# Causal low-rank attention with rotary parts, followed by gated expert layers

A Trainium2 kernel in raw Bass, and a series of changes to it. Each change is traced through the code, then its result is given.

The prologue builds constants and the modulation rows; `stage_attend`, `stage_route` and `stage_experts` then do attention, routing and the expert layers, each engine running its own queue with semaphores between queues. In `stage_attend` a loop of 66 slots handles four groups of four heads. The tensor engine writes query-by-key scores into a ring of three PSUM banks (5 to 7) and raises `c_rp`; the vector engine reduces each to row maxima and raises `c_rd`, which frees the bank. Once per group the maxima are folded, transposed, copied to `L.mr` and moved by DMA into row `MROW` of `L.q2`, signalled by `c_row{g}`. Two slots later `scores` recomputes the products with keys on the partitions, the scalar engine exponentiates them into `L.pt`, gpsimd zeroes later keys, and `values` accumulates into bank 4, whose row `HD` per head is the sum of weights used by `normalise`.

## The inputs

The reference program's inputs, by name, type and shape:

~~~text
L0_attn_x: float32 [8, 1024, 256]
L0_attn_W_kv: float32 [256, 64]
L0_attn_g_kv: float32 [64]
L0_attn_W_kdec: float32 [64, 256]
L0_attn_W_vdec: float32 [64, 256]
L0_attn_W_q: float32 [256, 128]
L0_attn_W_qdec: float32 [128, 256]
L0_attn_W_krope: float32 [256, 512]
L0_attn_W_qrope: float32 [128, 512]
L0_attn_W_o: float32 [256, 256]
L0_ffn_Wm: float32 [256, 256]
L0_ffn_bm: float32 [256]
L0_ffn_expert_emb: float32 [32, 16]
L0_ffn_W1: float32 [16, 32, 128]
L0_ffn_b1: float32 [16, 128]
L0_ffn_W2: float32 [16, 128, 32]
L0_ffn_b2: float32 [16, 32]
L0_ffn_Wo: float32 [256, 256]
L0_ffn_bo: float32 [256]
L0_c: float32 [8, 256]
L0_wmod: float32 [256, 1536]
~~~

## The kernel

This version passes the check below. Parts that the changes do not touch are left out, as marked.

~~~python
from contextlib import ExitStack
import numpy as np
import concourse.bass as bass
from concourse import mybir
F32 = mybir.dt.float32
F32R = mybir.dt.float32r
BF16 = mybir.dt.bfloat16
ALU = mybir.AluOpType
ACT = mybir.ActivationFunctionType
AX = mybir.AxisListType
P = 128
B, T, C = 8, 1024, 256
NT = T // P
CH = C // P
NH, HD, RD = 16, 16, 32
QD = HD + RD
KVR, QR = 64, 128
HG = 4
NG = NH // HG
HP = 64
NP = NH // 2
MROW = QD
VW = 32
SCALE = float(QD) ** -0.5
NEG = -1e38
PTS = 6
FH, FD, NE, FI = 8, 32, 16, 128
XS = 3 * FD + 2
EPS_RMS, EPS_LN = 1e-6, 1e-5
HALF = 512
def rope_tables():
# ... lines 32 to 35 left out
    lay = lambda a: np.ascontiguousarray(np.tile(a.T, (HG, 1))).astype(np.float32)
    return lay(np.cos(e)), lay(np.sin(e) * sign)
class Names:
    pass
def build(nc, dram):
    L = Names()
# ... lines 42 to 60 left out
    L.cvec = dram["cvec"]
    L.wmod = dram["wmod"]
    L.cos_t = dram["cos_t"]
    L.sin_t = dram["sin_t"]
    L.out = dram["out"]
    root = ExitStack()
    def sb(name, shape, dt=F32, ctx=None):
        return (ctx or root).enter_context(nc.sbuf_tensor(name, shape, dt))
    def sem(name):
        return root.enter_context(nc.semaphore(name))
    with root:
        L.mod_dram = nc.dram_tensor("mod_rows", [B, 6, C], F32, kind="Internal").ap()
        L.gt_dram = nc.dram_tensor("gate_rows", [FH * NE, T], F32, kind="Internal").ap()
        L.ident = sb("ident", [P, P])
        L.identb = sb("identb", [P, P], BF16)
        L.maskb = sb("maskb", [P, P], BF16)
        L.sum4 = sb("sum4", [P, FD])
        L.ones64 = sb("ones64", [KVR, 1])
        L.wqs = sb("wqs", [P, CH, QR])
        L.wkvs = sb("wkvs", [P, CH, KVR])
        L.wkr = sb("wkr", [P, CH, NH * RD])
        L.wqr = sb("wqr", [QR, NH * RD])
        L.wqc = sb("wqc", [QR, NH * HD])
        L.wkvd = sb("wkvd", [KVR, 2, C])
        L.neg1 = sb("neg1", [1, P])
        L.gkv = sb("gkv", [KVR, 1])
        L.wos = sb("wos", [P, CH, C])
        L.wms = sb("wms", [P, CH, C])
        L.wfs = sb("wfs", [P, CH, C])
        L.embd = sb("embd", [P, 4 * NE])
        L.w1s = sb("w1s", [XS, NE, FI], F32R)
        L.w2s = sb("w2s", [P, NE, FD])
        L.b2c = sb("b2c", [P, 4])
        L.bmc = sb("bmc", [P, CH])
        L.bor = sb("bor", [P, C])
        L.cos = sb("cos", [P, T])
        L.sin = sb("sin", [P, T])
        L.rank = sb("rank", [P, NE])
        L.mhalf = sb("mhalf", [P, NT])
        L.xs = sb("xs", [P, NT, C])
# ... lines 101 to 108 left out
        L.ps = root.enter_context(nc.psum_tensor("ps", [P, 8, HALF], F32))
        def bank(n, k=1):
            return L.ps[:, n:n + k, :].rearrange("p b c -> p (b c)")
        L.s_w = sem("s_w")
        L.s_wd = sem("s_wd")
        L.s_ws = sem("s_ws")
        L.s_wm = sem("s_wm")
        L.s_c = sem("s_c")
        L.s_pv = sem("s_pv")
        L.s_pp = sem("s_pp")
# ... lines 119 to 129 left out
        def clear(eng, names):
            for n in names:
                eng.sem_clear(L.S[n])
# ... lines 133 to 188 left out
def prologue(nc, e):
    with ExitStack() as ctx:
        def sb(name, shape, dt=F32):
            return ctx.enter_context(nc.sbuf_tensor(name, shape, dt))
# ... lines 193 to 221 left out
        with nc.Block() as block:
            @block.sync
            def _(sp):
                for dst, src in loads:
                    sp.dma_start(dst, src).then_inc(e.s_w, 16)
                sp.wait_ge(e.s_c, 1)
                for k in range(4):
                    sp.dma_start(e.embd[FD * k:FD * k + FD, NE * k:NE * k + NE], e.emb).then_inc(e.s_wd, 16)
                sp.wait_ge(e.s_pv, 2)
                sp.dma_start(e.w1s[0:32, :, :].bitcast(F32), w1h[0:32, :, :].bitcast(F32)).then_inc(e.s_ws, 16)
                sp.dma_start(e.w1s[32:64, :, :].bitcast(F32), w1l[32:64, :, :].bitcast(F32)).then_inc(e.s_ws, 16)
                sp.dma_start(e.w1s[64:97, :, :].bitcast(F32), w1h[64:97, :, :].bitcast(F32)).then_inc(e.s_ws, 16)
                sp.dma_start(e.w1s[97:98, :, :].bitcast(F32), w1l[97:98, :, :].bitcast(F32)).then_inc(e.s_ws, 16)
                sp.wait_ge(e.s_pv, 12)
                sp.dma_start(e.mod_dram.rearrange("b j c -> b (j c)"), mrow[:, :]).then_inc(e.s_wm, 16)
                sp.wait_ge(e.s_w, 16 * len(loads))
                sp.wait_ge(e.s_wd, 64)
                sp.wait_ge(e.s_ws, 64)
                sp.wait_ge(e.s_wm, 16)
            @block.gpsimd
            def _(g):
                g.memset(e.embd[:, :], 0.0).then_inc(e.s_c, 1)
                g.memset(e.ident[:, :], 0.0).then_inc(e.s_c, 1)
                g.memset(e.maskb[:, :], 0.0).then_inc(e.s_c, 1)
                g.memset(e.ones64[:, :], 1.0).then_inc(e.s_c, 1)
                g.memset(e.mhalf[:, :], -0.5).then_inc(e.s_c, 1)
                g.memset(e.neg1[:, :], -1.0).then_inc(e.s_c, 1)
                for k in range(NE):
                    g.memset(e.rank[:, k:k + 1], float(NE - k)).then_inc(e.s_c, 1)
                g.wait_ge(e.s_c, 3)
                g.affine_select(out=e.ident[:, :], in_=e.ident[:, :], compare_op=ALU.not_equal, fill=1.0,
                                base=0, pattern=[[-1, P]], channel_multiplier=1).then_inc(e.s_c, 1)
                g.affine_select(out=e.maskb[:, :], in_=e.maskb[:, :], compare_op=ALU.is_ge, fill=NEG,
                                base=0, pattern=[[-1, P]], channel_multiplier=1).then_inc(e.s_c, 1)
            consts = 6 + NE + 2
            @block.scalar
            def _(act):
                act.wait_ge(e.s_w, 16 * len(loads))
                nc.scalar.activation(cs_[:, :, :], ct_[:, :, :], ACT.Silu).then_inc(e.s_pa, 1)
            @block.tensor
            def _(pe):
                pe.wait_ge(e.s_pa, 1)
                for n in range(3):
                    for k in range(CH):
                        mm = pe.matmul(e.bank(n)[0:B, :], cs_[:, k, :], wmo[:, k, n * HALF:(n + 1) * HALF],
                                       start=(k == 0), stop=(k == CH - 1))
                mm.then_inc(e.s_pp, 1)
            @block.vector
            def _(v):
                v.wait_ge(e.s_w, 16 * len(loads))
                v.tensor_copy(w1h[:, :, :], w1t[:, :, :]).then_inc(e.s_pv, 1)
                v.wait_ge(e.s_pv, 1)
                v.tensor_tensor(w1l[:, :, :], w1t[:, :, :], w1h[:, :, :].bitcast(F32),
                                ALU.subtract).then_inc(e.s_pv, 1)
                v.tensor_scalar(e.wkvd[:, :, :], e.wkvd[:, :, :], e.gkv[:, 0:1], None, ALU.mult).then_inc(e.s_pv, 1)
                v.wait_ge(e.s_c, consts)
                v.tensor_copy(e.identb[:, :], e.ident[:, :]).then_inc(e.s_pv, 1)
                v.tensor_reduce(e.sum4[:, :], e.ident[:, :].rearrange("p (e o) -> p o e", o=FD), AX.X,
                                ALU.add).then_inc(e.s_pv, 1)
                v.wait_ge(e.s_pp, 1)
                m = mrow[:, :].rearrange("b (j c) -> b j c", c=C)
                v.tensor_copy(mrow[:, :], e.bank(0, 3)[0:B, :]).then_inc(e.s_pv, 1)
                v.wait_ge(e.s_pv, 6)
                v.tensor_scalar(m[:, 1::3, :], m[:, 1::3, :], 1.0, None, ALU.add).then_inc(e.s_pv, 1)
                ga = m[:, 2::3, :]
                v.tensor_scalar(g1[:, :, :], ga, -1.0, None, ALU.mult).then_inc(e.s_pv, 1)
                v.wait_ge(e.s_pv, 8)
                v.tensor_tensor(g2[:, :, :], ga, g1[:, :, :], ALU.max).then_inc(e.s_pv, 1)
                v.wait_ge(e.s_pv, 9)
                v.tensor_scalar(g1[:, :, :], ga, 0.0, 2.0, ALU.is_ge, ALU.mult).then_inc(e.s_pv, 1)
                v.tensor_scalar(g2[:, :, :], g2[:, :, :], 0.25, None, ALU.max).then_inc(e.s_pv, 1)
                v.wait_ge(e.s_pv, 11)
                v.scalar_tensor_tensor(out=ga, in0=g1[:, :, :], scalar=-1.0, in1=g2[:, :, :],
                                       op0=ALU.add, op1=ALU.mult).then_inc(e.s_pv, 1)
def load_next(sp, L, n):
    S = L.S
# ... lines 298 to 305 left out
def norm_stats(v, L):
    S = L.S
# ... lines 308 to 313 left out
    v.wait_ge(S["e_nst"], 2 * NT)
    v.tensor_scalar(L.vare[:, :], L.mv[:, :, 1], EPS_LN, None, ALU.add).then_inc(S["e_nst"], 1)
def norm_power(g, L):
    S = L.S
    g.wait_ge(S["e_nst"], 2 * NT + 1)
    g.tensor_tensor(L.rstd[:, :], L.vare[:, :], L.mhalf[:, :], ALU.pow).then_inc(S["e_nr"], 1)
def norm_rows(v, L):
    S = L.S
# ... lines 322 to 325 left out
def stage_first(nc, L):
    S = L.S
    with nc.Block() as block:
        @block.sync
        def _(sp):
            load_next(sp, L, 0)
            sp.wait_ge(S["e_nm"], 64)
        @block.vector
        def _(v):
            norm_stats(v, L)
            norm_rows(v, L)
        @block.gpsimd
        def _(g):
            norm_power(g, L)
def stage_attend(nc, L):
    bank, S, img = L.bank, L.S, L.img
    steps = [(c, j) for c in range(2) for j in range(4 * c + 4)]
    NS = len(steps)
    LAG = 2
    SLOTS = (NG + 1) * NS + LAG + 4
    PVB, RING = 4, 5
    SWAP = [(i + RD // 2) % RD for i in range(RD)]
    pairs = [(i, n, pr) for i in range(NT) for n in range(i // 4 + 1) for pr in range(2)]
    PER = len(pairs) // NS
    def first_query(c, j):
        return max(0, j - 4 * c) * P
    def key_range(i, n):
        return slice(n * HALF, min((n + 1) * HALF, (i + 1) * P))
    def main_step(s):
        k = s - NS - LAG
        return (k // NS, k % NS) if 0 <= k < NG * NS else None
    def side_parts(s):
        g, n = s // NS, s % NS
        parts = [[], []]
        if g < NG:
            for k in range(PER):
                parts[k * 2 // PER].append(("pair", g, pairs[PER * n + k]))
            if s == 0:
                parts[0] = [("rope", r) for r in range(4, 4 * NG)] + parts[0]
        return parts
    def row_of(s):
        return s // NS - 1 if s % NS == 0 and 1 <= s // NS <= NG else None
    def sums_of(s):
        k = s - NS - LAG
        if k >= 0 and k % NS == 6 and k // NS < NG:
            return k // NS, 0
        if k >= NS and k % NS == 2:
            return k // NS - 1, 1
        return None
    def rope_of(r):
        return r // 4, r // 2 % 2, r % 2
    def uses(items):
        return sum(2 if item[0] == "pair" else 1 for item in items)
    def ring_uses_to_row(group):
        n = 0
        for s in range(SLOTS):
            parts = side_parts(s)
            n += uses(parts[0])
            if row_of(s) is not None:
                n += 1
                if row_of(s) == group:
                    break
            n += (1 if sums_of(s) else 0) + uses(parts[1])
        return n
    diag = [j >= 4 * c for c, j in steps]
    diag_upto = [2 * sum(diag[:n + 1]) for n in range(NS)]
    DIAG = 2 * sum(diag)
    with nc.Block() as block:
        @block.tensor
        def _(pe):
            for c in range(2):
                for j in range(CH):
                    for t in range(4 * c, 4 * c + 4):
                        mm = pe.transpose(bank(CH * c + j)[:, (t % 4) * P:(t % 4 + 1) * P],
                                          L.xn[:, t, j * P:(j + 1) * P], L.ident[:, :])
                    mm.then_inc(S["a_tr"], 1)
            for c in range(2):
                pe.wait_ge(S["a_ht"], 2 * c + 2)
# ... lines 404 to 408 left out
            def rope(r, out):
                g, isk, c = rope_of(r)
                tk = slice(c * HALF, (c + 1) * HALF)
                hd = slice(g * HG * RD, (g + 1) * HG * RD)
                if isk:
                    for k in range(CH):
                        mm = pe.matmul(out, L.wkr[:, k, hd], L.ht[:, k, tk], start=(k == 0), stop=(k == CH - 1))
                else:
                    mm = pe.matmul(out, L.wqr[:, hd], L.qct[:, tk], start=True, stop=True)
                return mm
            for c in range(2):
                pe.wait_ge(S["a_latc"], c + 1)
                rope(c, bank(2 + c)).then_inc(S["p_mm"], 1)
            pe.wait_ge(S["a_sq"], 4)
            for t in range(NT):
                mm = pe.matmul(bank(0)[:, t:t + 1], L.kvsq[:, t * P:(t + 1) * P], L.ones64[:, :],
                               start=True, stop=True)
            mm.then_inc(S["a_ss"], 1)
            for c in range(2):
                rope(2 + c, bank(4 + c)).then_inc(S["p_mm"], 1)
            pe.wait_ge(S["a_r"], 1)
            for half, b in ((0, 6), (1, 0)):
                for c in range(2):
                    mm = pe.matmul(bank(b + c), L.wqc[:, half * P:(half + 1) * P],
                                   L.qct[:, c * HALF:(c + 1) * HALF], start=True, stop=True)
                mm.then_inc(S["p_qc"], 1)
            pe.wait_ge(S["a_rstd"], 1)
# ... lines 436 to 449 left out
            for half, b in ((0, 0), (1, 2)):
# ... lines 451 to 454 left out
                for t in range(4):
                    tok = slice((4 * half + t) * P, (4 * half + t + 1) * P)
                    mm = pe.matmul(bank(b + t // 2)[:, t % 2 * C:(t % 2 + 1) * C], L.kvt[:, tok], L.wkvd[:, 1, :],
                                   start=True, stop=True)
                mm.then_inc(S["p_v"], 1)
            used = [0]
            def ring():
                r = used[0]
                used[0] += 1
                if r >= 3:
                    pe.wait_ge(S["c_rd"], r - 2)
                return bank(RING + r % 3)
            def scores(g, n, pr):
                c, j = steps[n]
                f = first_query(c, j)
                u = 2 * (NS * g + n) + pr
                if n == 0 and pr == 0:
                    pe.wait_ge(S[f"c_row{g}"], 32)
                    if g == 0:
                        pe.wait_ge(S["a_vac"], 2)
                if u >= 2:
                    pe.wait_ge(S["c_exp"], u - 1)
                for hh in range(2):
                    rows = slice(HP * hh, HP * hh + MROW + 1)
                    mm = pe.matmul(bank(2 * (u % 2) + hh)[:, 0:HALF - f],
                                   L.k2[rows, 2 * g + pr, j * P:(j + 1) * P].bitcast(F32),
                                   L.q2[rows, 2 * g + pr, c * HALF + f:(c + 1) * HALF].bitcast(F32),
                                   start=True, stop=True)
                mm.then_inc(S["c_s"], 1)
            def values(g, n):
                c, j = steps[n]
                f = first_query(c, j)
                N = NS * g + n
                pe.wait_ge(S["c_exp"], 2 * (N + 1))
                pe.wait_ge(S["c_sel"], DIAG * g + diag_upto[n])
                if j == 0 and 2 * g + c:
                    pe.wait_ge(S["c_o"], 2 * g + c)
                for h in range(HG):
                    u = 2 * N + h // 2
                    mm = pe.matmul(bank(PVB)[h * VW:(h + 1) * VW, f:HALF], L.va[:, j, HG * g + h, :],
                                   L.pt[:, u % PTS, h % 2, f:HALF], start=(j == 0), stop=(j == 4 * c + 3))
                mm.then_inc(S["c_pv"], 1)
            def pair(g, i, n, pr):
                keys = key_range(i, n)
                w = keys.stop - keys.start
                diagonal = n == i // 4
                outs = [ring(), ring()]
                for hh in range(2):
                    rows = slice(HP * hh, HP * hh + QD)
                    mm = pe.matmul(outs[hh][:, 0:w], L.q2[rows, 2 * g + pr, i * P:(i + 1) * P],
                                   L.k2[rows, 2 * g + pr, keys], start=True, stop=not diagonal)
                    if not diagonal:
                        mm.then_inc(S["c_rp"], 1)
                if diagonal:
                    for out in outs:
                        pe.matmul(out[:, w - P:w], L.identb[:, :], L.maskb[:, :], start=False,
                                  stop=True).then_inc(S["c_rp"], 1)
            def side(items):
                for item in items:
                    if item[0] == "pair":
                        pair(item[1], *item[2])
                    else:
                        rope(item[1], ring()).then_inc(S["c_rp"], 1)
            def turn_row(g):
                out = ring()
                pe.wait_ge(S["c_mf"], g + 1)
                pe.transpose(out[0:HG * NT, 0:P], L.mxf[:, g % 2, :], L.ident[:, :]).then_inc(S["c_rp"], 1)
            def turn_sums(g, c):
                out = ring()
                pe.wait_ge(S["c_o"], 2 * g + c + 1)
                for t in range(4):
                    mm = pe.transpose(out[:, t * P:(t + 1) * P], L.ot[:, c, t * P:(t + 1) * P], L.ident[:, :])
                mm.then_inc(S["c_rp"], 1)
            for s in range(SLOTS):
                parts = side_parts(s)
                now, before = main_step(s), main_step(s - 1)
                if s == 0:
                    pe.wait_ge(S["p_ev"], 6)
                    side(parts[0][:4 * NG - 4])
                    parts[0] = parts[0][4 * NG - 4:]
                if s < NG * NS and s % NS == 0:
                    pe.wait_ge(S[f"p_mv{s // NS}"], 16 * 2 * HG)
                    if s == 0:
                        pe.wait_ge(S["p_cq0"], 16 * HG)
                        pe.wait_ge(S["p_ck0"], 16 * HG)
                    if s == NS:
                        pe.wait_ge(S["p_cq1"], 16 * (NH - HG))
                        pe.wait_ge(S["p_ck1"], 16 * (NH - HG))
                if now:
                    scores(*now, 0)
                side(parts[0])
                if row_of(s) is not None:
                    turn_row(row_of(s))
                if now:
                    scores(*now, 1)
                if sums_of(s):
                    turn_sums(*sums_of(s))
                if before:
                    values(*before)
                side(parts[1])
                if s < NS + LAG:
                    for _ in range(3):
                        pe.matmul(bank(PVB), L.identb[:, :], L.identb[:, :].unsqueeze(1).broadcast_to([P, 4, P]),
                                  start=True, stop=True)
        @block.vector
        def _(v):
            for c in range(2):
                for j in range(CH):
                    n = CH * c + j
                    v.wait_ge(S["a_tr"], n + 1)
                    v.tensor_scalar(L.ht[:, j, c * HALF:(c + 1) * HALF], bank(n), L.moda[:, 1, j:j + 1],
                                    L.moda[:, 0, j:j + 1], ALU.mult, ALU.add).then_inc(S["a_ht"], 1)
            for c in range(2):
                v.wait_ge(S["a_lat"], 2 * c + 1)
                v.tensor_copy(L.qct[:, c * HALF:(c + 1) * HALF], bank(6 + c)).then_inc(S["a_latc"], 1)
            def rope(r, src, freed):
                c = rope_of(r)[2]
                tk = slice(c * HALF, (c + 1) * HALF)
                if r >= 3:
                    v.wait_ge(S["p_add"], r - 2)
                v.stream_shuffle(L.rt[:, r % 3, 1, :], src, SWAP).then_inc(S["p_sh"], 1)
                v.tensor_tensor(L.rt[:, r % 3, 0, :], src, L.cos[:, tk], ALU.mult).then_inc(freed, 1)
                v.wait_ge(S["p_sh"], r + 1)
                v.tensor_tensor(L.rt[:, r % 3, 1, :], L.rt[:, r % 3, 1, :], L.sin[:, tk],
                                ALU.mult).then_inc(S["p_rt"], 1)
            for c in range(2):
                v.wait_ge(S["p_mm"], c + 1)
                rope(c, bank(2 + c), S["p_ev"])
            v.wait_ge(S["a_ss"], 1)
            v.tensor_scalar(L.vare[:, :], bank(0)[:, 0:NT], 1.0 / KVR, EPS_RMS, ALU.mult,
                            ALU.add).then_inc(S["a_r"], 1)
            for c in range(2):
                v.wait_ge(S["p_mm"], 2 + c + 1)
                rope(2 + c, bank(4 + c), S["p_ev"])
            for half, b in ((0, 4), (1, 6)):
                v.wait_ge(S["p_kc"], half + 1)
                v.wait_ge(S["a_rsc"], 1)
                v.tensor_tensor(L.ck[:, half, :], bank(b, 2), L.rsb[:, :], ALU.mult).then_inc(S["p_ev"], 1)
            used = [0]
            def ring():
                used[0] += 1
                v.wait_ge(S["c_rp"], used[0])
                return bank(RING + (used[0] - 1) % 3)
            def largest(g, i, n, pr):
                keys = key_range(i, n)
                for hh in range(2):
                    out = ring()
                    v.tensor_reduce(L.mx[:, g % 2, (2 * hh + pr) * NT + i, n:n + 1], out[:, 0:keys.stop - keys.start],
                                    AX.X, ALU.max).then_inc(S["c_rd"], 1)
            def side(items):
                for item in items:
                    if item[0] == "pair":
                        largest(item[1], *item[2])
                    else:
                        rope(item[1], ring(), S["c_rd"])
            def fold_row(g):
                v.wait_ge(S["c_rd"], used[0])
                v.tensor_reduce(L.mxf[:, g % 2, :], L.mx[:, g % 2, :, :], AX.X, ALU.max).then_inc(S["c_mf"], 1)
            def copy_row(g):
                out = ring()
                if g >= 2:
                    v.wait_ge(S[f"c_row{g - 2}"], 32)
                v.tensor_copy(L.mr[:, g % 2, :], out[0:HG * NT, 0:P]).then_inc(S["c_rd"], 1)
            def normalise(g, c):
                src = ring().rearrange("p (t h w) -> p t h w", t=4, w=VW)
                m = 2 * g + c
                if m == 0:
                    v.wait_ge(S["p_cq0"], 16 * HG)
                    v.wait_ge(S["p_cq1"], 16 * (NH - HG))
                v.reciprocal(L.rs[:, c, :, :], src[:, :, :, HD]).then_inc(S["c_rs"], 1)
                v.wait_ge(S["c_rs"], m + 1)
                dst = L.ao[:, 4 * c:4 * c + 4, g * HG * HD:(g + 1) * HG * HD]
                v.tensor_tensor(dst.rearrange("p t (h d) -> p t h d", d=HD), src[:, :, :, 0:HD],
                                L.rs[:, c, :, :].unsqueeze(3).broadcast_to([P, 4, HG, HD]),
                                ALU.mult).then_inc(S["c_rd"], 1)
            v.memset(L.mx[:, :, :, 1:2], NEG).then_inc(S["c_k1"], 1)
            v.wait_ge(S["c_k1"], 1)
            for s in range(SLOTS):
                parts = side_parts(s)
                side(parts[0])
                if row_of(s) is not None:
                    copy_row(row_of(s))
                if sums_of(s):
                    normalise(*sums_of(s))
                side(parts[1])
                if s < NG * NS and s % NS == NS - 1:
                    fold_row(s // NS)
        @block.scalar
        def _(act):
            for c in range(2):
                act.wait_ge(S["a_lat"], 2 * c + 2)
                nc.scalar.copy(L.kvt[:, c * HALF:(c + 1) * HALF], bank(4 + c)[0:KVR, :]).then_inc(S["a_sq"], 1)
                nc.scalar.activation(L.kvsq[:, c * HALF:(c + 1) * HALF], bank(4 + c)[0:KVR, :],
                                     ACT.Square).then_inc(S["a_sq"], 1)
            for half, b in ((0, 6), (1, 0)):
                act.wait_ge(S["p_qc"], half + 1)
                nc.scalar.copy(L.cq[:, half, :], bank(b, 2)).then_inc(S["a_qcc"], 1)
                if half == 0:
                    act.wait_ge(S["a_qcc"], 1)
                    for h in range(HG):
                        base = HP * (h % 2) + RD
                        act.dma_start(L.q2[base:base + HD, h // 2, :].bitcast(F32),
                                      L.cq[HD * h:HD * h + HD, 0, :]).then_inc(S["p_cq0"], 16)
            act.wait_ge(S["p_rs"], 1)
            nc.scalar.copy(L.rsb[:, :], bank(2, 2)).then_inc(S["a_rsc"], 1)
            act.wait_ge(S["a_rstd"], 1)
            for half, b in ((0, 0), (1, 2)):
                act.wait_ge(S["p_v"], half + 1)
                for t in range(4):
                    tile = 4 * half + t
                    src = bank(b, 2)[:, t * C:(t + 1) * C].rearrange("p (h d) -> p h d", d=HD)
                    ins = nc.scalar.activation(L.va[:, tile, :, 0:HD], src, ACT.Copy, scale=L.rstd[:, tile:tile + 1])
                ins.then_inc(S["a_vac"], 1)
            def weights(g, n, pr):
                c, j = steps[n]
                f = first_query(c, j)
                N = NS * g + n
                u = 2 * N + pr
                act.wait_ge(S["c_s"], u + 1)
                if N >= 3:
                    act.wait_ge(S["c_pv"], N - 2)
                nc.scalar.activation(L.pt[:, u % PTS, :, f:HALF], L.ps[:, 2 * (u % 2):2 * (u % 2) + 2, 0:HALF - f],
                                     ACT.Exp, scale=SCALE).then_inc(S["c_exp"], 1)
            def outputs(g, c):
                m = 2 * g + c
                act.wait_ge(S["c_pv"], NS * g + (4 if c == 0 else NS))
                if m >= 2:
                    act.wait_ge(S["c_rs"], m - 1)
                nc.scalar.copy(L.ot[:, c, :], bank(PVB)).then_inc(S["c_o"], 1)
            for s in range(SLOTS):
                now = main_step(s)
                k = s - NS - LAG
                if now:
                    weights(*now, 0)
                    weights(*now, 1)
                if k >= 0 and k % NS == 4 and k // NS < NG:
                    outputs(k // NS, 0)
                if k >= NS and k % NS == 0:
                    outputs(k // NS - 1, 1)
        @block.gpsimd
        def _(g):
            L.clear(g, L.names_e)
            g.memset(L.va[:, :, :, HD:HD + 1], 1.0).then_inc(S["p_one"], 1)
            g.memset(L.va[:, :, :, HD + 1:VW], 0.0).then_inc(S["p_one"], 1)
            def add(r):
                gr, isk, c = rope_of(r)
                g.wait_ge(S["p_rt"], r + 1)
                if gr:
                    g.wait_ge(S[f"p_mv{gr - 1}"], 16 * 2 * HG)
                g.tensor_tensor(L.rc[:, isk, c * HALF:(c + 1) * HALF], L.rt[:, r % 3, 0, :],
                                L.rt[:, r % 3, 1, :], ALU.add).then_inc(S["p_add"], 1)
            for r in range(2):
                add(r)
            g.wait_ge(S["a_r"], 1)
            g.tensor_tensor(L.rstd[:, :], L.vare[:, :], L.mhalf[:, :], ALU.pow).then_inc(S["a_rstd"], 1)
            for r in range(2, 4):
                add(r)
            def select(gr, n):
                c, j = steps[n]
                f = first_query(c, j)
                for pr in range(2):
                    u = 2 * (NS * gr + n) + pr
                    g.wait_ge(S["c_exp"], u + 1)
                    blk = L.pt[:, u % PTS, :, f:f + P]
                    g.affine_select(out=blk, in_=blk, compare_op=ALU.is_ge, fill=0.0, base=0,
                                    pattern=[[0, 2], [1, P]], channel_multiplier=-1).then_inc(S["c_sel"], 1)
            for s in range(SLOTS):
                now = main_step(s)
                for part in side_parts(s):
                    for item in part:
                        if item[0] == "rope":
                            add(item[1])
                if now and diag[now[1]]:
                    select(*now)
        @block.sync
        def _(sp):
            def move_rope(g, k):
                dst = (L.q2, L.k2)[k]
                sp.wait_ge(S["p_add"], 4 * g + 2 * k + 2)
                for h in range(HG):
                    base = HP * (h % 2)
                    sp.dma_start(dst[base:base + RD, 2 * g + h // 2, :].bitcast(F32),
                                 L.rc[RD * h:RD * h + RD, k, :]).then_inc(S[f"p_mv{g}"], 16)
# ... lines 738 to 743 left out
            def move_row(g):
                sp.wait_ge(S["c_rd"], ring_uses_to_row(g))
                for hh in range(2):
                    sp.dma_start(L.q2[HP * hh + MROW:HP * hh + MROW + 1, 2 * g:2 * g + 2, :].bitcast(F32),
                                 L.mr[2 * NT * hh:2 * NT * hh + 2 * NT, g % 2, :]).then_inc(S[f"c_row{g}"], 16)
            move_rope(0, 0)
            move_rope(0, 1)
# ... lines 751 to 782 left out
def stage_route(nc, L):
    S, bank = L.S, L.bank
    G = NT * FH
    with nc.Block() as block:
        @block.tensor
        def _(pe):
            for c in range(2):
                for j in range(CH):
                    for t in range(4 * c, 4 * c + 4):
                        mm = pe.transpose(bank(CH * c + j)[:, (t % 4) * P:(t % 4 + 1) * P],
                                          L.ao[:, t, j * P:(j + 1) * P], L.ident[:, :])
                    mm.then_inc(S["d_tr"], 1)
            pe.wait_ge(S["d_w"], 5)
            for t in range(NT):
                pe.wait_ge(S["d_at"], 2 * (t // 4) + 2)
                if t >= 4:
                    pe.wait_ge(S["d_x1"], t - 3)
                for k in range(CH):
                    mm = pe.matmul(bank(4 + t % 4)[:, 0:C], L.at[:, k, t * P:(t + 1) * P], L.wog[:, k, :],
                                   start=(k == 0), stop=(k == CH - 1))
                mm.then_inc(S["d_o"], 1)
            for c in range(2):
                for j in range(CH):
                    for t in range(4 * c, 4 * c + 4):
                        pe.wait_ge(S["d_xn"], t + 1)
                        mm = pe.transpose(bank(CH * c + j)[:, (t % 4) * P:(t % 4 + 1) * P],
                                          L.xn2[:, t, j * P:(j + 1) * P], L.ident[:, :])
                    mm.then_inc(S["d_tr2"], 1)
            for c in range(2):
                pe.wait_ge(S["d_h2"], 2 * c + 2)
                for j in range(CH):
                    for k in range(CH):
                        mm = pe.matmul(bank(4 + 2 * c + j), L.wms[:, k, j * P:(j + 1) * P],
                                       L.h2t[:, k, c * HALF:(c + 1) * HALF], start=(k == 0), stop=(k == CH - 1))
                    mm.then_inc(S["d_t"], 1)
            for t in range(NT):
                pe.wait_ge(S["d_t32"], 2 * (t // 4) + 2)
                for j in range(CH):
                    o = (t % 4) * P + j * 4 * NE
                    mm = pe.matmul(bank(t // 4)[:, o:o + 4 * NE], L.t32[:, j, t * P:(t + 1) * P], L.embd[:, :],
                                   start=True, stop=True)
            mm.then_inc(S["d_lg"], 1)
            pe.wait_ge(S["d_r"], 17)
            for t in range(NT):
                mm = pe.transpose(bank(2 + t // 4)[:, (t % 4) * P:(t % 4 + 1) * P],
                                  L.eb[:, t * FH:(t + 1) * FH, :].rearrange("p a b -> p (a b)"), L.ident[:, :])
            mm.then_inc(S["d_gt"], 1)
        @block.vector
        def _(v):
# ... lines 832 to 835 left out
            for t in range(NT):
                v.wait_ge(S["d_o"], t + 1)
                v.tensor_tensor(L.xs[:, t, :], bank(4 + t % 4)[:, 0:C], L.xs[:, t, :], ALU.add).then_inc(S["d_x1"], 1)
                v.wait_ge(S["d_x1"], t + 1)
                v.bn_stats(L.stat[:, t, :], L.xs[:, t, :]).then_inc(S["d_st"], 1)
# ... lines 841 to 843 left out
            v.wait_ge(S["d_st"], 2 * NT)
            v.tensor_scalar(L.vare[:, :], L.mv[:, :, 1], EPS_LN, None, ALU.add).then_inc(S["d_st"], 1)
            v.wait_ge(S["d_rstd"], 1)
            for t in range(NT):
                v.tensor_scalar(L.xn2[:, t, :], L.xs[:, t, :], L.mv[:, t, 0:1], L.rstd[:, t:t + 1],
                                ALU.subtract, ALU.mult).then_inc(S["d_xn"], 1)
            for c in range(2):
                for j in range(CH):
                    n = CH * c + j
                    v.wait_ge(S["d_tr2"], n + 1)
                    v.tensor_scalar(L.h2t[:, j, c * HALF:(c + 1) * HALF], bank(n), L.modc[:, 1, j:j + 1],
                                    L.modc[:, 0, j:j + 1], ALU.mult, ALU.add).then_inc(S["d_h2"], 1)
            for n in range(4):
                c, j = n // 2, n % 2
# ... lines 858 to 863 left out
            def step(ins):
                done[0] += 1
                ins.then_inc(S["d_r"], 1)
                v.wait_ge(S["d_r"], done[0])
            def wide(a):
                return a.unsqueeze(2).broadcast_to([P, G, NE])
# ... lines 870 to 896 left out
        def _(act):
            for n in range(4):
                c, j = n // 2, n % 2
                act.wait_ge(S["d_tr"], n + 1)
                nc.scalar.copy(L.at[:, j, c * HALF:(c + 1) * HALF], bank(n)).then_inc(S["d_at"], 1)
            for n in range(4):
                c, j = n // 2, n % 2
                act.wait_ge(S["d_t"], n + 1)
                tk = slice(c * HALF, (c + 1) * HALF)
                nc.scalar.activation(L.t32[:, j, tk], bank(4 + n), ACT.Identity,
                                     bias=L.bmc[:, j:j + 1]).then_inc(S["d_t32"], 1)
                act.wait_ge(S["d_t32"], n + 1)
                nc.scalar.copy(L.thi[:, j, tk], L.t32[:, j, tk]).then_inc(S["d_hi"], 1)
            act.wait_ge(S["d_r"], 3)
            nc.scalar.activation(L.ec[:, :, :], L.ec[:, :, :], ACT.Exp).then_inc(S["d_e"], 1)
        @block.gpsimd
        def _(g):
            L.clear(g, L.names_a)
            L.clear(g, L.names_c)
            g.memset(L.x2[3 * FD:XS, :, :].bitcast(F32), 1.0).then_inc(S["d_one"], 1)
            g.wait_ge(S["d_one"], 1)
            g.wait_ge(S["d_st"], 2 * NT + 1)
            g.tensor_tensor(L.rstd[:, :], L.vare[:, :], L.mhalf[:, :], ALU.pow).then_inc(S["d_rstd"], 1)
        @block.sync
        def _(sp):
            for n in range(4):
                c, j = n // 2, n % 2
                tk = slice(c * HALF, (c + 1) * HALF)
                sp.wait_ge(S["d_hi"], n + 1)
                sp.wait_ge(S["d_lo"], n + 1)
                for h in range(4):
                    rows = slice(FD * h, FD * h + FD)
                    for k, src in enumerate((L.thi, L.thi, L.tlo)):
                        sp.dma_start(L.x2[FD * k:FD * k + FD, 4 * j + h, tk].bitcast(F32),
                                     src[rows, j, tk].bitcast(F32)).then_inc(S["d_x2"], 16)
            sp.wait_ge(S["d_x2"], 16 * 48)
def stage_experts(nc, L):
    S, bank = L.S, L.bank
    EG = NE // 4
    NQ = FH * EG
    HM, GB, AC = 8, 4, 5
    EARLY = 18
    with nc.Block() as block:
# ... lines 940 to 991 left out
        def _(act):
            for u in range(4 * NQ):
                act.wait_ge(S["e_l1"], u + 1)
                if u >= HM:
                    act.wait_ge(S["e_l2"], 2 * (u // 4) - 2)
                nc.scalar.activation(L.hm[:, u % HM, :], bank(2 * (u % 3), 2), ACT.Gelu).then_inc(S["e_gelu"], 1)
        @block.sync
        def _(sp):
            sp.dma_start(L.gt_dram, L.gt[:, :]).then_inc(S["e_gd"], 16)
            sp.wait_ge(S["e_gd"], 16)
            for q in range(NQ):
                if q >= GB:
                    sp.wait_ge(S["e_gy"], 2 * (q - GB) + 2)
                if q == GB:
                    load_next(sp, L, (L.img + 1) & (B - 1))
                for k in range(4):
                    sp.dma_start(L.gb[FD * k:FD * k + FD, q % GB, :],
                                 L.gt_dram[4 * q + k:4 * q + k + 1, :].broadcast_to([FD, T])
                                 ).then_inc(S[f"e_gb{q % GB}"], 16)
            for c in range(2):
                sp.wait_ge(S["e_x2"], 4 * c + 4)
                dst = L.out[bass.ds(L.img, 1)].rearrange("a (t p) c -> p (a t) c", p=P)
                sp.dma_start(dst[:, 4 * c:4 * c + 4, :], L.ob[:, 4 * c:4 * c + 4, :]).then_inc(S["e_out"], 16)
            sp.wait_ge(S["e_out"], 32)
            sp.wait_ge(S["e_nm"], 64)
        @block.vector
        def _(v):
            def gated(q, c):
                h, eg = q // EG, q % EG
                v.wait_ge(S["e_l2"], 2 * q + c + 1)
                if c == 0:
                    v.wait_ge(S[f"e_gb{q % GB}"], 64 * (q // GB + 1))
                tk = slice(c * HALF, (c + 1) * HALF)
                if eg == 0:
                    if h >= AC and c == 0:
                        v.wait_ge(S["e_cs"], 2)
                    dst = L.acc[:, h % AC, tk]
                else:
                    if h and c == 0:
                        v.wait_ge(S["e_add"], 3 * h + eg - 3)
                    dst = L.gy[:, eg - 1, tk]
                v.scalar_tensor_tensor(out=dst, in0=bank(6 + c), scalar=L.b2c[:, eg:eg + 1],
                                       in1=L.gb[:, q % GB, tk], op0=ALU.add, op1=ALU.mult).then_inc(S["e_gy"], 1)
            def gathered(j):
                for c in range(2):
                    v.wait_ge(S["e_cs"], 2 * j + c + 1)
                    v.tensor_copy(L.ct[:, j, c * HALF:(c + 1) * HALF], bank(6 + c)).then_inc(S["e_ct"], 1)
            for q in range(NQ):
                gated(q, 0)
                gated(q, 1)
                if q == 12:
                    norm_stats(v, L)
                if q == 16:
                    norm_rows(v, L)
                if q == EARLY:
                    gathered(0)
            gathered(1)
            v.wait_ge(S["e_xb"], 1)
            for t in range(NT):
                v.wait_ge(S["e_o"], t + 1)
                v.tensor_tensor(L.ob[:, t, :], bank(t % 6)[:, 0:C], L.xs[:, t, :], ALU.add).then_inc(S["e_x2"], 1)
        @block.gpsimd
        def _(g):
            L.clear(g, L.names_d)
            g.tensor_tensor(L.xs[:, :, :], L.xs[:, :, :], L.bog[:, :].unsqueeze(1).broadcast_to([P, NT, C]),
                            ALU.add).then_inc(S["e_xb"], 1)
            for h in range(FH):
                for eg in range(1, EG):
                    q = EG * h + eg
                    if q == 13:
                        norm_power(g, L)
                    g.wait_ge(S["e_gy"], 2 * q + 2)
                    if eg > 1:
                        g.wait_ge(S["e_add"], 3 * h + eg - 1)
                    g.tensor_tensor(L.acc[:, h % AC, :], L.acc[:, h % AC, :], L.gy[:, eg - 1, :],
                                    ALU.add).then_inc(S["e_add"], 1)
_INS = {
    "x": "L0_attn_x", "w_kv": "L0_attn_W_kv", "g_kv": "L0_attn_g_kv", "w_kdec": "L0_attn_W_kdec",
# ... lines 1070 to 1075 left out
def kernel(**inputs):
# ... lines 1077 to 1081 left out
    for name, a in [(k, np.ascontiguousarray(inputs[n])) for k, n in _INS.items()] + [("cos_t", cos), ("sin_t", sin)]:
        arrays[f"in_{name}"] = a
        dram[name] = nc.dram_tensor(f"in_{name}", a.shape, mybir.dt.from_np(a.dtype), kind="ExternalInput").ap()
    dram["out"] = nc.dram_tensor("out", (B, T, C), F32, kind="ExternalOutput").ap()
# ... lines 1086 to 1090 left out
~~~

## The check

Each version is built for the chip and then run in the instruction-level simulator with its race detector on. The run must end, and the outputs must be finite and agree with the reference within bounds. A version can fail by a data race (a PSUM bank conflict among them), a semaphore race, a deadlock, NaN or inf, wrong values, a read of memory that it has not written, or a refusal by the build. The simulator fills memory that was never written with NaN and refuses most reads of bytes that still belong to an earlier tile.

## Change 1, to the kernel above

~~~diff
--- before.py
+++ after.py
@@ -501,14 +501,8 @@
                 outs = [ring(), ring()]
                 for hh in range(2):
                     rows = slice(HP * hh, HP * hh + QD)
-                    mm = pe.matmul(outs[hh][:, 0:w], L.q2[rows, 2 * g + pr, i * P:(i + 1) * P],
-                                   L.k2[rows, 2 * g + pr, keys], start=True, stop=not diagonal)
-                    if not diagonal:
-                        mm.then_inc(S["c_rp"], 1)
-                if diagonal:
-                    for out in outs:
-                        pe.matmul(out[:, w - P:w], L.identb[:, :], L.maskb[:, :], start=False,
-                                  stop=True).then_inc(S["c_rp"], 1)
+                    pe.matmul(outs[hh][:, 0:w], L.q2[rows, 2 * g + pr, i * P:(i + 1) * P],
+                              L.k2[rows, 2 * g + pr, keys], start=True, stop=True).then_inc(S["c_rp"], 1)
             def side(items):
                 for item in items:
                     if item[0] == "pair":
~~~

The change drops the `identb`/`maskb` matmul from `pair`, so each key block is a single start-and-stop matmul that increments `c_rp`, and `largest` reduces diagonal blocks unmasked. Two things are to be checked: whether a row maximum that may come from a later key is still a usable shift for the exponentials, and whether `c_rp` still rises once per `ring` use, after the bank's last write.

For a diagonal block `key_range(i, n)` ends at `(i + 1) * P`, so the block holds at most 127 keys later than a given query, all in its last 128 columns. `largest` and `fold_row` reduce the blocks to one number per query, and `turn_row`, `copy_row` and `move_row` put it into row `MROW` of `q2`, where every key of that query meets the same shift. The weights are masked elsewhere: `select` fills 0.0 where the key follows the query, and `values` waits for `c_sel`. Column `HD` of `va` is 1.0, so `normalise` divides by a sum carrying the same factor, which cancels. With `SCALE` at 48 to the power -0.5, a row loses its weights only if a later key in its block scores about 600 or more above every allowed one.

Each `pair` takes two `ring` banks, and each now has one matmul, its only writer, with its own `c_rp` increment. `rope`, `turn_row` and `turn_sums` raise it once per use, on their last write. The Trainium skill's TensorE page states that matmuls complete in program order, so `v.wait_ge(S["c_rp"], used[0])` passes only when that use's bank is complete.

Verdict: it passes the check.

Result: the version passed the check.

## Change 2, on top of change 1

~~~diff
--- before.py
+++ after.py
@@ -73,7 +73,7 @@
         L.gt_dram = nc.dram_tensor("gate_rows", [FH * NE, T], F32, kind="Internal").ap()
         L.ident = sb("ident", [P, P])
         L.identb = sb("identb", [P, P], BF16)
-        L.maskb = sb("maskb", [P, P], BF16)
+        L.maskd = sb("maskd", [P, HALF])
         L.sum4 = sb("sum4", [P, FD])
         L.ones64 = sb("ones64", [KVR, 1])
         L.wqs = sb("wqs", [P, CH, QR])
@@ -242,7 +242,7 @@
             def _(g):
                 g.memset(e.embd[:, :], 0.0).then_inc(e.s_c, 1)
                 g.memset(e.ident[:, :], 0.0).then_inc(e.s_c, 1)
-                g.memset(e.maskb[:, :], 0.0).then_inc(e.s_c, 1)
+                g.memset(e.maskd[:, :], 0.0).then_inc(e.s_c, 1)
                 g.memset(e.ones64[:, :], 1.0).then_inc(e.s_c, 1)
                 g.memset(e.mhalf[:, :], -0.5).then_inc(e.s_c, 1)
                 g.memset(e.neg1[:, :], -1.0).then_inc(e.s_c, 1)
@@ -251,7 +251,7 @@
                 g.wait_ge(e.s_c, 3)
                 g.affine_select(out=e.ident[:, :], in_=e.ident[:, :], compare_op=ALU.not_equal, fill=1.0,
                                 base=0, pattern=[[-1, P]], channel_multiplier=1).then_inc(e.s_c, 1)
-                g.affine_select(out=e.maskb[:, :], in_=e.maskb[:, :], compare_op=ALU.is_ge, fill=NEG,
+                g.affine_select(out=e.maskd[:, HALF - P:], in_=e.maskd[:, HALF - P:], compare_op=ALU.is_ge, fill=NEG,
                                 base=0, pattern=[[-1, P]], channel_multiplier=1).then_inc(e.s_c, 1)
             consts = 6 + NE + 2
             @block.scalar
@@ -344,6 +344,7 @@
     LAG = 2
     SLOTS = (NG + 1) * NS + LAG + 4
     PVB, RING = 4, 5
+    FILL = 6
     SWAP = [(i + RD // 2) % RD for i in range(RD)]
     pairs = [(i, n, pr) for i in range(NT) for n in range(i // 4 + 1) for pr in range(2)]
     PER = len(pairs) // NS
@@ -380,12 +381,12 @@
         n = 0
         for s in range(SLOTS):
             parts = side_parts(s)
-            n += uses(parts[0])
+            n += uses(parts[0]) + uses(parts[1])
             if row_of(s) is not None:
                 n += 1
                 if row_of(s) == group:
                     break
-            n += (1 if sums_of(s) else 0) + uses(parts[1])
+            n += 1 if sums_of(s) else 0
         return n
     diag = [j >= 4 * c for c, j in steps]
     diag_upto = [2 * sum(diag[:n + 1]) for n in range(NS)]
@@ -497,7 +498,6 @@
             def pair(g, i, n, pr):
                 keys = key_range(i, n)
                 w = keys.stop - keys.start
-                diagonal = n == i // 4
                 outs = [ring(), ring()]
                 for hh in range(2):
                     rows = slice(HP * hh, HP * hh + QD)
@@ -537,17 +537,17 @@
                 if now:
                     scores(*now, 0)
                 side(parts[0])
+                if now:
+                    scores(*now, 1)
+                side(parts[1])
                 if row_of(s) is not None:
                     turn_row(row_of(s))
-                if now:
-                    scores(*now, 1)
                 if sums_of(s):
                     turn_sums(*sums_of(s))
                 if before:
                     values(*before)
-                side(parts[1])
                 if s < NS + LAG:
-                    for _ in range(3):
+                    for _ in range(FILL):
                         pe.matmul(bank(PVB), L.identb[:, :], L.identb[:, :].unsqueeze(1).broadcast_to([P, 4, P]),
                                   start=True, stop=True)
         @block.vector
@@ -589,12 +589,25 @@
                 used[0] += 1
                 v.wait_ge(S["c_rp"], used[0])
                 return bank(RING + (used[0] - 1) % 3)
+            spared = []
+            def spare(w):
+                k = len(spared)
+                if k >= 6:
+                    v.wait_ge(S["c_rd"], spared[k - 6])
+                spared.append(used[0])
+                return L.rt[:, k % 3, k // 3 % 2, 0:w]
             def largest(g, i, n, pr):
                 keys = key_range(i, n)
+                w = keys.stop - keys.start
                 for hh in range(2):
                     out = ring()
-                    v.tensor_reduce(L.mx[:, g % 2, (2 * hh + pr) * NT + i, n:n + 1], out[:, 0:keys.stop - keys.start],
-                                    AX.X, ALU.max).then_inc(S["c_rd"], 1)
+                    dst = L.mx[:, g % 2, (2 * hh + pr) * NT + i, n:n + 1]
+                    if n == i // 4:
+                        v.tensor_tensor_reduce(out=spare(w), in0=out[:, 0:w], in1=L.maskd[:, HALF - w:], scale=1.0,
+                                               scalar=-3e38, op0=ALU.add, op1=ALU.max,
+                                               accum_out=dst).then_inc(S["c_rd"], 1)
+                    else:
+                        v.tensor_reduce(dst, out[:, 0:w], AX.X, ALU.max).then_inc(S["c_rd"], 1)
             def side(items):
                 for item in items:
                     if item[0] == "pair":
@@ -625,12 +638,16 @@
             v.wait_ge(S["c_k1"], 1)
             for s in range(SLOTS):
                 parts = side_parts(s)
+                if s == 0:
+                    side(parts[0][:4 * NG - 4])
+                    parts[0] = parts[0][4 * NG - 4:]
+                    v.wait_ge(S["p_add"], 4 * NG)
                 side(parts[0])
+                side(parts[1])
                 if row_of(s) is not None:
                     copy_row(row_of(s))
                 if sums_of(s):
                     normalise(*sums_of(s))
-                side(parts[1])
                 if s < NG * NS and s % NS == NS - 1:
                     fold_row(s // NS)
         @block.scalar
~~~

The change replaces `maskb` by `maskd`, which the vector engine adds in a `tensor_tensor_reduce` with scratch in `L.rt`, moves row and sum turns after `parts[1]`, and raises filler matmuls to six. Two things are to be checked: whether every `L.rt` slot from `spare` is free of `rope`, `add` and earlier reductions when written, and whether tensor, vector and `ring_uses_to_row` agree on `ring` order.

`rope` writes `L.rt[:, r % 3]` and `add` on gpsimd reads it, raising `p_add` once for each r from 0 to 15. The vector queue issues all twelve ring ropes, then waits for `p_add` at `4 * NG`, 16; afterwards only `spare` hands out `L.rt`. That wait closes no circle: `rope` 15 already needs `p_add` at 13, hence `add(12)` and `p_mv2`, and adds 13 to 15 need only that and `p_rt` increments already issued. `spare` cycles through six slots and, from k = 6, waits for `c_rd` at `spared[k - 6]`, the ring number of the reduction that last wrote the slot. Each ring use raises `c_rd` once, so that write has finished. The new instruction has one PSUM input, `in0`, which the Trainium skill's PSUM page allows.

Tensor and vector queues both take `parts[0]`, `parts[1]`, row, sums, and `ring_uses_to_row` adds in that order. For group 0 all three give 12 + 13 * 4 + 1 = 65. `turn_row(0)` is issued in slot 12, before `scores` waits on `c_row0` in slot 14.

Verdict: it passes the check.

Result: the version passed the check.

## Change 3, to the kernel above

~~~diff
--- before.py
+++ after.py
@@ -73,7 +73,8 @@
         L.gt_dram = nc.dram_tensor("gate_rows", [FH * NE, T], F32, kind="Internal").ap()
         L.ident = sb("ident", [P, P])
         L.identb = sb("identb", [P, P], BF16)
-        L.maskb = sb("maskb", [P, P], BF16)
+        L.mka = sb("mka", [P, 2, HP, 2], BF16)
+        L.mkb = sb("mkb", [P, 2, HP, 2], BF16)
         L.sum4 = sb("sum4", [P, FD])
         L.ones64 = sb("ones64", [KVR, 1])
         L.wqs = sb("wqs", [P, CH, QR])
@@ -242,18 +243,27 @@
             def _(g):
                 g.memset(e.embd[:, :], 0.0).then_inc(e.s_c, 1)
                 g.memset(e.ident[:, :], 0.0).then_inc(e.s_c, 1)
-                g.memset(e.maskb[:, :], 0.0).then_inc(e.s_c, 1)
+                g.memset(e.mka[:, :, :, :], 0.0).then_inc(e.s_c, 1)
                 g.memset(e.ones64[:, :], 1.0).then_inc(e.s_c, 1)
                 g.memset(e.mhalf[:, :], -0.5).then_inc(e.s_c, 1)
                 g.memset(e.neg1[:, :], -1.0).then_inc(e.s_c, 1)
                 for k in range(NE):
                     g.memset(e.rank[:, k:k + 1], float(NE - k)).then_inc(e.s_c, 1)
-                g.wait_ge(e.s_c, 3)
+                g.memset(e.mkb[:, :, :, :], 0.0).then_inc(e.s_c, 1)
+                g.wait_ge(e.s_c, 7 + NE)
                 g.affine_select(out=e.ident[:, :], in_=e.ident[:, :], compare_op=ALU.not_equal, fill=1.0,
                                 base=0, pattern=[[-1, P]], channel_multiplier=1).then_inc(e.s_c, 1)
-                g.affine_select(out=e.maskb[:, :], in_=e.maskb[:, :], compare_op=ALU.is_ge, fill=NEG,
-                                base=0, pattern=[[-1, P]], channel_multiplier=1).then_inc(e.s_c, 1)
-            consts = 6 + NE + 2
+                for h in range(2):
+                    g.wait_ge(e.s_c, 8 + NE + 4 * h)
+                    rows = slice(HP * h, HP * h + HP)
+                    for out, cmp, fill, pattern in (
+                            (e.mka[rows, 0, :, :], ALU.not_equal, 1.0, [[-1, HP], [0, 2]]),
+                            (e.mka[rows, 1, :, 0], ALU.not_equal, 1.0, [[-1, HP]]),
+                            (e.mkb[rows, 0, :, :], ALU.is_ge, NEG, [[-1, HP], [0, 2]]),
+                            (e.mkb[rows, 1, :, 1], ALU.not_equal, NEG, [[-1, HP]])):
+                        g.affine_select(out=out, in_=out, compare_op=cmp, fill=fill,
+                                        base=0, pattern=pattern, channel_multiplier=1).then_inc(e.s_c, 1)
+            consts = 7 + NE + 1 + 8
             @block.scalar
             def _(act):
                 act.wait_ge(e.s_w, 16 * len(loads))
@@ -344,6 +354,7 @@
     LAG = 2
     SLOTS = (NG + 1) * NS + LAG + 4
     PVB, RING = 4, 5
+    FILL = 6
     SWAP = [(i + RD // 2) % RD for i in range(RD)]
     pairs = [(i, n, pr) for i in range(NT) for n in range(i // 4 + 1) for pr in range(2)]
     PER = len(pairs) // NS
@@ -380,12 +391,12 @@
         n = 0
         for s in range(SLOTS):
             parts = side_parts(s)
-            n += uses(parts[0])
+            n += uses(parts[0]) + uses(parts[1])
             if row_of(s) is not None:
                 n += 1
                 if row_of(s) == group:
                     break
-            n += (1 if sums_of(s) else 0) + uses(parts[1])
+            n += 1 if sums_of(s) else 0
         return n
     diag = [j >= 4 * c for c, j in steps]
     diag_upto = [2 * sum(diag[:n + 1]) for n in range(NS)]
@@ -506,9 +517,14 @@
                     if not diagonal:
                         mm.then_inc(S["c_rp"], 1)
                 if diagonal:
-                    for out in outs:
-                        pe.matmul(out[:, w - P:w], L.identb[:, :], L.maskb[:, :], start=False,
-                                  stop=True).then_inc(S["c_rp"], 1)
+                    for part in range(2):
+                        for hh, out in enumerate(outs):
+                            rows = slice(HP * hh, HP * hh + HP)
+                            mm = pe.matmul(out[:, w - P:w], L.mka[rows, part, :, :].rearrange("p a b -> p (a b)"),
+                                           L.mkb[rows, part, :, :].rearrange("p a b -> p (a b)"),
+                                           start=False, stop=part == 1)
+                            if part == 1:
+                                mm.then_inc(S["c_rp"], 1)
             def side(items):
                 for item in items:
                     if item[0] == "pair":
@@ -543,17 +559,17 @@
                 if now:
                     scores(*now, 0)
                 side(parts[0])
+                if now:
+                    scores(*now, 1)
+                side(parts[1])
                 if row_of(s) is not None:
                     turn_row(row_of(s))
-                if now:
-                    scores(*now, 1)
                 if sums_of(s):
                     turn_sums(*sums_of(s))
                 if before:
                     values(*before)
-                side(parts[1])
                 if s < NS + LAG:
-                    for _ in range(3):
+                    for _ in range(FILL):
                         pe.matmul(bank(PVB), L.identb[:, :], L.identb[:, :].unsqueeze(1).broadcast_to([P, 4, P]),
                                   start=True, stop=True)
         @block.vector
@@ -597,9 +613,10 @@
                 return bank(RING + (used[0] - 1) % 3)
             def largest(g, i, n, pr):
                 keys = key_range(i, n)
+                w = keys.stop - keys.start
                 for hh in range(2):
                     out = ring()
-                    v.tensor_reduce(L.mx[:, g % 2, (2 * hh + pr) * NT + i, n:n + 1], out[:, 0:keys.stop - keys.start],
+                    v.tensor_reduce(L.mx[:, g % 2, (2 * hh + pr) * NT + i, n:n + 1], out[:, 0:w],
                                     AX.X, ALU.max).then_inc(S["c_rd"], 1)
             def side(items):
                 for item in items:
@@ -631,12 +648,15 @@
             v.wait_ge(S["c_k1"], 1)
             for s in range(SLOTS):
                 parts = side_parts(s)
+                if s == 0:
+                    side(parts[0][:4 * NG - 4])
+                    parts[0] = parts[0][4 * NG - 4:]
                 side(parts[0])
+                side(parts[1])
                 if row_of(s) is not None:
                     copy_row(row_of(s))
                 if sums_of(s):
                     normalise(*sums_of(s))
-                side(parts[1])
                 if s < NG * NS and s % NS == NS - 1:
                     fold_row(s // NS)
         @block.scalar
~~~

The change builds the diagonal mask from two 64-row products of `mka` and `mkb`, moves row and sum turns after `parts[1]`, and raises the filler matmuls to six. Two things are to be checked: whether the two products sum to `NEG` exactly where the key follows the query, and whether the tensor queue, the vector queue and `ring_uses_to_row` take `ring` uses in one order.

In part 0, `mka` is 1.0 where row r equals a, for both values of b, and `mkb` is `NEG` where a' exceeds r. Their product over 64 rows gives `NEG` where key // 2 exceeds query // 2. In part 1, `mka` has 1.0 only at b = 0 and `mkb` has `NEG` only at r = a', b' = 1, so the product is `NEG` for an even query and the odd key just after it. The two sets are disjoint and together are exactly key > query. Both matmuls use `start=False` on columns that the score matmul has just written, where the Trainium skill's PSUM page says they accumulate; part 1 raises `c_rp` once per bank. The constants are ordered too: 23 memsets, then `s_c` runs 24, 28, 32, and `consts` is 32.

Both queues take `parts[0]`, `parts[1]`, row, sums; the vector split at slot 0 keeps the sequence. `ring_uses_to_row` gives 12 + 13 * 4 + 1 = 65 for group 0 and 12 + 25 * 4 + 2 + 1 = 115 for group 1, the same as `used[0]` at each `copy_row`. The fillers stay in bank 4, before the first `values` in slot 15.

Verdict: it passes the check.

Result: the version passed the check.

## Change 4, on top of change 3

~~~diff
--- before.py
+++ after.py
@@ -396,7 +396,7 @@
                 n += 1
                 if row_of(s) == group:
                     break
-            n += 1 if sums_of(s) else 0
+            n += (1 if sums_of(s) else 0) + uses(parts[1])
         return n
     diag = [j >= 4 * c for c, j in steps]
     diag_upto = [2 * sum(diag[:n + 1]) for n in range(NS)]
~~~

The change adds `uses(parts[1])` to the increment at the end of each iteration of `ring_uses_to_row`, besides the one at its start. Two things are to be checked: whether the returned count equals the `ring` uses up to and including `copy_row` for that group, and whether `c_rd` can reach that count before the tensor queue's wait on `c_row{g}` in `scores`.

Slot 0 has 12 ropes and two pairs, 16 ring uses, and slots 1 to 11 have 4 each, so 60 precede slot 12. There both queues take 4 more for the pairs and one for the row: `copy_row(0)` is use 65. The function already adds `uses(parts[0]) + uses(parts[1])` at the top of each iteration. The added term counts the second pair again, 2 in each of slots 0 to 11, before the `break` in slot 12. It returns 65 + 24 = 89 for group 0.

`move_row(0)` therefore waits for `c_rd` at 89 before it starts the DMAs that raise `c_row0`. The tensor queue goes through slots 0 to 13 with 12 + 14 * 4 + 1 = 69 ring uses. In slot 14, `scores(*now, 0)` comes before that slot's `side` and waits for `c_row0` at 32. The vector queue serves 69 uses, leaving `c_rd` at 69, and then waits for `c_rp` at 70. Use 70 lies behind the tensor queue's wait, that wait needs sync's DMAs, and sync needs 20 more vector reads. None of the three can move, and the scalar engine waits for the first `c_s`.

Verdict: it deadlocks.

Result: the version deadlocked.

~~~text
DeadlockException: Deadlock detected!
simulate(): machine quiescent with 35 timeline(s) still parked — deadlock:
  core 0 I-2098: parked on SemWait { wait: SyncWait { sync_type: semaphore, id: 145, ant_name: Some("c_rp"), wait_mode: sem_ge_imm, wait_value: Some(70), wait_reg: None }, receive_overhead_ns: 7 }
  core 0 I-2100: parked on DeviceAcquire { device: Engine { engine: DVE, component: WAIT_STAGE }, role: OTHER, parts: DeviceParts { mask: 65535, mode: 0 } }
  core 0 I-2102: parked on DeviceAcquire { device: Engine { engine: DVE, component: WAIT_STAGE }, role: OTHER, parts: DeviceParts { mask: 65535, mode: 0 } }
  core 0 I-2104: parked on DeviceAcquire { device: Engine { engine: DVE, component: WAIT_STAGE }, role: OTHER, parts: DeviceParts { mask: 65535, mode: 0 } }
[cut]
~~~
